# A change to a kernel

A Trainium2 kernel in raw Bass for eight cores. Each change is traced through the code before it is run; then its result is given, and at the end why.

## The inputs

The reference program's inputs, by name, type and shape, before any split over the cores:

~~~text
L0_attn_x: float32 [4, 2048, 2048]
L0_attn_Wq: float32 [2048, 1024]
L0_attn_Wk: float32 [2048, 1024]
L0_attn_Wkg1: float32 [2048, 16]
L0_attn_Wkg2: float32 [16, 1024]
L0_attn_bkg2: float32 [1024]
L0_attn_Wv: float32 [2048, 2048]
L0_attn_Wg: float32 [2048, 2048]
L0_attn_bg: float32 [2048]
L0_attn_Wo: float32 [2048, 2048]
L0_ffn_w_gate: float32 [8192, 2048]
L0_ffn_w_up: float32 [8192, 2048]
L0_ffn_w_down: float32 [2048, 8192]
~~~

## The kernel

This version passes the check below. Parts that the changes do not touch are left out, as marked.

~~~python
import contextlib
import numpy as np
import concourse.bass as bass
import concourse.mybir as mybir
from concourse.bass_utils import run_bass_kernel_spmd
F32 = mybir.dt.float32
BF16 = mybir.dt.bfloat16
FP16 = mybir.dt.float16
FP8 = mybir.dt.float8e4
I8T = mybir.dt.int8
U16 = mybir.dt.uint16
AF = mybir.ActivationFunctionType
OP = mybir.AluOpType
AX = mybir.AxisListType
D = 2048
H = 8
DV = 256
CH = 128
TOK = 1024
NCH = TOK // CH
GA = 512
CPG = GA // CH
NG = TOK // GA
I8 = 8192
EPS = 1e-5
LN16 = float(np.log(16.0))
CW2 = float(1.0 / np.sqrt(2048.0))
CW8 = float(1.0 / np.sqrt(8192.0))
def hadamard(n):
    h = np.array([[1.0]], np.float32)
    while h.shape[0] < n:
        h = np.block([[h, h], [h, -h]])
    return np.ascontiguousarray(h, np.float32)
def tile_cols(w, m=128):
    di, no = w.shape
    t = w.reshape(di // 128, 128, no // m, m).transpose(2, 1, 0, 3)
# ... lines 37 to 43 stand in the diff
    def __init__(self, h, sem):
        self.h, self.sem, self.n, self.last, self.met = h, sem, {}, None, {}
    def __call__(self, instr, sem=None):
        sem = self.sem if sem is None else sem
        self.n[sem.name] = self.n.get(sem.name, 0) + 1
        self.last = (sem, self.n[sem.name])
        instr.then_inc(sem, 1)
        return self.last
    def wait(self):
        if self.last:
            self.h.wait_ge(*self.last)
    def need(self, tok):
        if tok and self.met.get(tok[0].name, 0) < tok[1]:
            self.met[tok[0].name] = tok[1]
            self.h.wait_ge(*tok)
def gate_up_order():
    alone, both = list(range(NS)), list(range(NS, 64))
    steps = [("g", oc, (0,)) for oc in alone] + [("g", oc, (0, 1)) for oc in both]
    for i, b in enumerate(both):
        steps.append(("u", b, (0, 1)))
        steps += [("u", a, (0,)) for a in alone if a * len(both) // NS == i]
    steps.append(("g", 0, (1,)))
    for oc in alone[1:]:
        steps += [("g", oc, (1,)), ("u", oc - 1, (1,))]
    return steps + [("u", NS - 1, (1,))]
STEPS_GU = gate_up_order()
NGU = len(STEPS_GU)
DN1, DNJ, LAST = NGU + 48, NGU + 96, NGU + 106
NSTEP = NGU + 112
def unit_table():
    table, k = [], 0
    for kind, oc, grps in STEPS_GU:
        table.append([(k + i, g) for i, g in enumerate(grps)])
        k += len(grps)
    return table, k
UNITS, NUNIT = unit_table()
LAST_UNIT = [max(k for us in UNITS for k, g in us if g == gg) for gg in range(2)]
FIRST_UP = min(s for s in range(NGU) if STEPS_GU[s][0] == "u")
FIRST_1 = min(s for s in range(NGU) if 1 in STEPS_GU[s][2])
# ... lines 83 to 89 stand in the diff
        self.job, self.of, self.stored, self.nstore, self.nload = None, None, False, 0, 0
class Early:
    def __init__(self, what):
        self.what, self.job, self.stored, self.nstore = what, None, True, 0
class Job:
    def __init__(self, n, what, entry, pos, eng, count, slot, prev):
        self.n, self.what, self.entry, self.pos = n, what, entry, pos
        self.eng, self.count, self.slot, self.prev, self.early = eng, count, slot, prev, None
        self.nth = prev.nth + 1 if prev else 1
        self.col = 64 * (what[0] == "u") + what[1]
def entry_table():
    ents, at_step, jobs, first = [], [], [], {}
    count, last, turn = {"a": 0, "v": 0, "t": 0}, {}, [0]
    sums = iter([(kind, i) for kind in "gud" for i in range(64)])
    sums_left = {"g": 64, "u": 64, "d": 64}
    JOB, COPY, EARLY = 3.0, 0.76, list(range(8)) + list(range(10, 48, 5))
    def add_job(what, entry, eng, slots):
        count[eng] += 1
        slot = slots[turn[0] % len(slots)]
        turn[0] += 1
        jobs.append(Job(len(jobs), what, entry, entry.i if entry else len(ents) - 1, eng, count[eng],
                        slot, last.get(slot)))
        last[slot] = jobs[-1]
    def add_sum(eng, slots):
        what = next(sums)
        sums_left[what[0]] -= 1
        add_job(what, None, eng, slots)
    def add_early(what, slots):
        first[what] = Early(what)
        add_job(what, None, "t", slots)
        jobs[-1].early, first[what].job = first[what], jobs[-1]
    def add(what, step, slots):
        e = Entry(len(ents), what, step)
        ents.append(e)
        if what in first:
            e.of = first[what]
            e.of.stored = True
        else:
            first[what] = e
            add_job(what, e, "t", slots)
            e.job = jobs[-1]
        return e
    for eng in SUMS_ATT:
# ... lines 133 to 139 stand in the diff
        at_step.append(add((kind, oc), s, slots))
        dma = max(dma, pe - 8.0) + (JOB + COPY * (oc < NS) if new else COPY)
        pe = max(pe, dma - 8.0) + 3.45 * len(grps) + (
            0.45 if LAST_1[0] + LEAD[0] <= s < LAST_1[0] + LEAD[0] + 32 else 0.0)
        dma += 0.4 * len(grps) * (kind == "u") + 0.76 * (LAST_1[0] + 2 <= s < LAST_1[0] + 34)
        n = 0
        while n < len(grps) and s >= NS + 2:
            if sums_left["u"] and (dma + JOB <= pe or sums_left["u"] > FIRST_UP - 6 - s):
                add_sum("a", slots)
                dma += JOB
            elif sums_left["d"] and not sums_left["u"] and dma + JOB <= pe:
# ... lines 151 to 157 stand in the diff
            else:
                break
            n += 1
    for s in range(112):
        at_step.append(add(("d", s % 48 if s < 96 else s - 48), NGU + s, (0, 1, 2, 7)))
    ns, nl, ne = [0] * RING, [0] * RING, [0] * 8
    for j in jobs:
        if j.early:
            ne[j.slot] += 1
            j.early.nstore = ne[j.slot]
    for e in ents:
        if e.stored:
            ns[e.slot] += 1
            e.nstore = ns[e.slot]
        if e.of is not None:
            nl[e.slot] += 1
            e.nload = nl[e.slot]
    return ents, at_step, jobs
ENTS, ENT_AT, JOBS = entry_table()
SUMS, FJOBS = JOBS[:len(SUMS_ATT)], JOBS[len(SUMS_ATT):]
def sums_done(kind, eng):
# ... lines 179 to 185 stand in the diff
def copies_after(step):
    return [e for e in ENTS if e.of is not None and ENTS[e.i - RING].step + 1 == step]
STEP_SUM = [None] + [1 + max(s for s in range(NGU) for j in jobs_of_step(s)
# ... lines 189 to 195 stand in the diff
        self.t_stats, self.t_xh, self.t_tr = prep or ([], [], [])
        self.had = [t_had + q for q in range(nq)]
        self.out = [nq + q if q < rot else q - rot for q in range(nq)]
        free = [x for x in range(nq + 4) if x not in self.out]
        free = sorted(free, key=lambda x: (x < nq, x)) if rot < nq else free
        spare, self.M, self.A = free[0], free[1], free[2:4]
        idx, self.pairs = list(self.out), []
        def rec(lo, m):
            nonlocal spare
            if m == 1:
                return
            rec(lo, m // 2)
            rec(lo + m // 2, m // 2)
            for i in range(m // 2):
                a, b = lo + i, lo + m // 2 + i
                sa, sb = idx[a], idx[b]
                self.pairs.append((sa, sb, spare, lo + m - 1, m == nq))
                idx[a], spare = spare, sa
        rec(0, nq)
        self.idx, self.spare = idx, spare
        self.finals = [x for p in self.pairs if p[4] for x in (p[2], p[1])]
        self.free = [spare, self.M] + self.A
# ... lines 218 to 239 left out
        self.t_col = t + (3 if n else 2)
        self.t_bc = t + (4 if n else 3)
        t = self.t_bc
# ... lines 243 to 253 left out
            vb, ab = vfree(t), afree(t)
        self.t_end = t
class Long:
    def __init__(self, n, last, base):
        nq = 16
        self.n, self.nq, self.idx = n, nq, list(range(nq))
        self.t_stats, self.t_xh, self.t_tr, self.pairs = [], [], [], []
        self.spare, self.M, self.A = nq, nq + 1, [nq + 2, nq + 3]
        self.free = [self.spare, self.M] + self.A
        self.b_bc, self.b_q = base
        self.t_load = last + 2
        self.had = [last + LEAD[n - 2] + q for q in range(2 * nq)]
        self.t_abs = [None] * nq
        self.t_max = [None] + [self.had[2 * j + 1] + 1 for j in range(1, nq)]
        self.t_fold = max(self.t_max[-1], STEP_SUM[2]) + 1
        self.t_col = self.t_fold + (3 if n == 2 else 2)
        self.t_bc = self.t_fold + (5 if n == 2 else 3)
        self.t_q = [self.t_bc + i for i in range(nq)]
        self.t_qc = list(self.t_q)
        t = self.t_qc[-1] + 1
        self.t_end = t
XF = [
# ... lines 276 to 283 stand in the diff
x0.t_abs, x0.t_max, x0.t_fold, x0.t_col, x0.t_bc = [None] * 4, [None, -10, -10, -10], -9, -5, -4
# ... lines 285 to 292 stand in the diff
        for g in grps if kind == "u" else ():
            first.setdefault(s + LAG, []).append((g, oc))
            done[g, oc // 4] = s + LAG + 1
    for (g, q), s in sorted(done.items(), key=lambda x: (x[1], x[0])):
        saves.setdefault(s, []).append((g, q))
    u = 48
    for s in range(NSTEP):
        for g, oc in first.get(s, ()):
            unit["first", g, oc] = u
            u += 1
        for x in XF[2:]:
            if s in x.had:
                unit["second", x.n - 2, s - x.had[0]] = u
# ... lines 306 to 314 stand in the diff
    return (u // 4, u % 4) if u < 8 else (2 + u % 2, (u - 8) // 2)
RU, B4, n_ru, n_b4 = {}, {}, 0, 0
for d in range(5):
    for c in range(NCH):
        us = [("v", d, c)] + ([("s", d, 0), ("s", d, 1)] if c == 1 else []) if d < 4 else []
        for u in us + ([("g", d - 1, c)] if d else []):
            RU[u] = n_ru
            n_ru += 1
        bs = [("k", d - 1, c // 2 + 1)] if d and c in (0, 2, 4) else []
        bs += [("k", d, 0)] if d < 4 and c == 6 else []
        for b in bs + ([("o", 2 * (d - 2) + (c - 4) // 2, c % 2)] if d >= 2 and c >= 4 else []):
            B4[b] = n_b4
            n_b4 += 1
for h, vh in ((6, 0), (6, 1), (7, 0), (7, 1)):
    B4[("o", h, vh)] = n_b4
    n_b4 += 1
def pj(g, j):
    return 15 - j if g else j
def build():
    nc = bass.Bass("TRN2", target_bir_lowering=False)
    din = lambda name, shape: nc.dram_tensor(name, shape, F32, kind="ExternalInput").ap()
    x_own = din("x_own", [TOK, D])
# ... lines 337 to 350 left out
    tern_gu = nc.dram_tensor("tern_gu", [2 * NS * 128, D], FP8, kind="Internal").ap()
    tern_d = nc.dram_tensor("tern_d", [64 * 128, D], FP8, kind="Internal").ap()
    hid_d = [nc.dram_tensor(f"hid{g}", [I8, GA], FP16, kind="Internal").ap() for g in range(NG)]
    x1_d = nc.dram_tensor("x1_d", [TOK, D], BF16, kind="Internal").ap()
    top = contextlib.ExitStack()
    RA = lambda name, shape, dt: top.enter_context(nc.sbuf_tensor(name, shape, dt))
    SEM = lambda name: top.enter_context(nc.semaphore(name))
# ... lines 358 to 365 left out
    rstdo = RA("rstdo", [128, 2 * NCH], F32)
# ... lines 367 to 382 left out
    KB = 1024
    O_X, O_R, O_P0, O_K, O_Q0, O_Q1 = 0, 32 * KB, 64 * KB, 96 * KB, 128 * KB, 144 * KB
    O_W, O_M = 160 * KB, 184 * KB
    assert BASE + O_M + 20 * KB <= nc.sbuf_usable_end
# ... lines 387 to 389 left out
    x_res = AT("x_res", [128, NCH, D], BF16, O_X)
# ... lines 391 to 401 left out
    xh_pre = AT("xh_pre", [128, NCH, D], BF16, O_K)
    kp = AT("kp", [128, NCH, 1024], BF16, O_Q0)
# ... lines 404 to 416 left out
    dl = AT("dl", [128, H * NCH], F32, O_M + 19 * KB + 512)
    bso = AT("bso", [128, 2 * NCH, 6], F32, O_M + 18 * KB)
    mvo = AT("mvo", [128, 2 * NCH, 2], F32, O_M + 18 * KB + 512)
    idb_t, mask_t = im_t[:, 0:128], im_t[:, 128:256]
    kq = AT("kq", [128, H, NCH, 2, CH], BF16, O_K)
    o_h = AT("o_h", [128, H, NCH, DV], FP16, O_K)
    wq_s = [AT(f"wq_s{i}", [128, 16, 128], BF16, O_Q0 + 4 * KB * i) for i in range(4)]
    gkln = AT("gkln", [128, 1024], FP16, O_Q1)
    gkc = AT("gkc", [128, NCH, CH], F32, O_Q1 + 2 * KB)
    e1 = [AT(f"e1_{i}", [128, 1024], BF16, O_Q1 + (6, 12)[i] * KB) for i in range(2)]
    e3 = [AT(f"e3_{i}", [128, 1024], BF16, O_Q1 + (8, 14)[i] * KB) for i in range(2)]
    rmask = AT("rmask", [128, NCH, CH], FP16, O_Q1 + 10 * KB)
# ... lines 429 to 432 left out
    v_p = AT("v_p", [128, NCH, 2 * DV], BF16, O_M)
# ... lines 434 to 438 left out
    a_t = [AT(f"a_t{c}", [128, D], FP16, O_M + 4 * KB * c) for c in range(CPG)]
# ... lines 440 to 448 left out
    XQ_DST = [[quad(xq[g], q) for q in range(4)] for g in range(2)] + [
        [SLOTS[2 + g][XF[2 + g].idx[q]].bitcast(BF16) for q in range(16)] for g in range(2)]
    y_t = [[SLOTS[2 + g][XF[2 + g].free[c]] for c in range(CPG)] for g in range(2)]
    late = [SLOTS[2][XF[2].idx[q]] for q in range(16)]
# ... lines 453 to 483 left out
    s_av, s_ar, s_x1 = SEM("attn_var"), SEM("attn_rstd"), SEM("x1_ready")
    s_wab, s_wav = SEM("weight_abs"), SEM("weight_abs_vector")
    s_sr, s_sm, s_sc2 = SEM("stat_red"), SEM("stat_mm"), SEM("stat_scale")
    s_x1s, s_x1l = SEM("x1_saved"), [SEM(f"x1_loaded{i}") for i in range(5)]
# ... lines 488 to 504 left out
    def used(step):
        if step < NGU:
            return s_gu, UNITS[step][-1][0] + 1
        d = step - NGU
        if d % 16 == 15:
            return s_dnb, (d // 16 + 1) * 4
        assert step < LAST
# ... lines 512 to 522 left out
    def wait_job(h, j):
        if j.early:
            h.wait_ge(s_es[j.slot], 16 * j.early.nstore)
        else:
            h.wait_ge({"a": s_wab, "v": s_wav, "t": s_ter}[j.eng], j.count)
# ... lines 528 to 534 left out
    def copy_of(what):
        kind, i = what
# ... lines 537 to 556 left out
    def tensor_program(t):
# ... lines 558 to 643 left out
        for q in range(32):
# ... lines 645 to 649 left out
            elif q == 1:
                t.wait_ge(s_kpe[1], 8)
            for c in range(NCH):
                mm = t.matmul(out=ps[q % 4][:, 0:512], lhsT=xh_pre[:, c, j * 128:(j + 1) * 128],
                              rhs=kp[:, c, half * 512:(half + 1) * 512], start=(c == 0),
                              stop=(c == NCH - 1))
# ... lines 656 to 693 left out
        def bank_free(r):
            if r >= 3:
                t.wait_ge(s_re, r - 2)
            elif r == 0:
# ... lines 698 to 746 left out
        def o_transposes(h, vh):
# ... lines 748 to 750 left out
            for c in range(NCH):
# ... lines 752 to 778 left out
        for d in range(5):
            e, f = d - 1, d - 2
            for c in range(NCH):
# ... lines 782 to 798 left out
        def wo_part(G, u, js):
            cb, ci = wo_order(G, u)
            for j in js:
                mm = t.matmul(out=ps[u % 4][:, 0:512],
                              lhsT=P_T[G][:, pj(G, j), ci * 128:(ci + 1) * 128],
                              rhs=wo_s[cb][:, j, :], start=(j == 0), stop=(j == 15))
            if js[-1] == 15:
                mm.then_inc(s_wm, 1)
        def wo_unit(G, u):
            if G == 0 and u in (4, 8, 9):
                t.wait_ge(s_wo[wo_order(G, u)[0]], 16)
            t.wait_ge(s_we, 16 * G + u - 3)
            wo_part(G, u, range(16))
# ... lines 812 to 815 left out
        for ci in range(CPG):
            wo_part(0, ci, range(12))
# ... lines 818 to 822 left out
        for ci in range(CPG):
            wo_part(0, ci, range(12, 16))
        def weight_sums(n):
            t.wait_ge(s_sr, n + 1)
            t.wait_ge(s_oe, 4 * NCH) if n == 0 else t.wait_ge(s_bcc, 4 if n == 1 or DOWN_FIRST else 5)
# ... lines 828 to 831 left out
        def prep_transposes(x, c):
            t.wait_ge(s_xh, x.n * CPG + c + 1)
            if x.n == 0 and c == 0:
                t.wait_ge(s_b4e, n_b4)
                t.wait_ge(s_tu, 7 * H)
                t.wait_ge(s_oe, 4 * NCH)
# ... lines 838 to 872 left out
        def max_transposes(x):
# ... lines 874 to 876 left out
            t.wait_ge(s_sc2, (1, 1, 3 if DOWN_FIRST else 2, 3)[x.n])
# ... lines 878 to 888 left out
        def beside(step):
            for g, oc in FIRST_AT.get(step, ()):
                first_pass(g, oc, [k for k, gg in UNITS[step - LAG] if gg == g][0])
            for x in XF:
# ... lines 893 to 897 left out
                elif step in x.had:
                    second_pass(x.n - 2, step - x.had[0])
                if step == x.t_col:
                    max_transposes(x)
                if step == x.t_bc:
                    broadcast(x, 0)
                if step == x.t_bc + 1 and x.n < 2:
# ... lines 905 to 910 left out
        def gate_up(step):
            e = ENT_AT[step]
            wait_tile(e)
            for k, g in UNITS[step]:
                t.wait_ge(s_gue, k - 3) if k >= 4 else t.wait_ge(s_we, 29 + k)
                for j in range(16):
                    if j % 4 == 0 and step in (0, FIRST_1):
# ... lines 918 to 921 left out
        def down_part(step, g, tok, bank):
            k4 = (step - NGU) % 16
            w = tq[ENT_AT[step].slot][:].rearrange("p j c -> p (j c)")
# ... lines 925 to 931 left out
        def down(step):
            b, k4 = (step - NGU) // 16, (step - NGU) % 16
            wait_tile(ENT_AT[step])
            if b in (0, 3):
                t.wait_ge(s_xq, 8 + 16 * (b // 3) + k4 + 1)
            for g in range(2) if b == 6 else (b // 3,):
                for tok in range(CPG):
                    if k4 == 0 and b == 0:
                        t.wait_ge(s_gue, NUNIT - 3 + tok)
                    elif k4 == 0 and b != 3:
                        t.wait_ge(s_dev, 4 * (0, 0, 1, 2, 2, 3, 4 + g)[b] + tok + 1)
                    mm = down_part(step, g, tok, tok + 4 * (b in (3, 5) or g and b == 6))
                    if k4 == 15:
                        mm.then_inc(s_dnb, 1)
            if k4 < 15:
                mm.then_inc(s_dn, 1)
        def down_last():
            for g in range(2):
                for tok in range(CPG):
                    for step in range(LAST, NSTEP):
                        if g == 0 and tok == 0:
                            wait_tile(ENT_AT[step])
                        mm = down_part(step, g, tok, 4 * g + tok)
                    mm.then_inc(s_dnb, 1)
        for step in range(WO0 + 4, 0):
            if step == WO0 + 6:
                weight_sums(0)
            beside(step)
            wo_unit(step >= WO1, step - (WO1 if step >= WO1 else WO0))
# ... lines 961 to 967 stand in the diff
    def vector_program(v):
        own = Own(v, own_v)
        for tile in (t1p[0], t1p[1], t1o):
            v.memset(tile[:], 1.0)
        for i, val in enumerate(CVALS):
            ms = v.memset(cst_t[:, i:i + 1], val)
        ms.then_inc(s_set, 1)
        def x_stats(n):
            v.wait_ge(s_xin[n % 2], 16 * (n // 2 + 1))
            if n >= 1:
                own.wait()
            for i in range(4):
                own(v.bn_stats(out=bst[:, 0, 6 * i:6 * i + 6],
                               in_=xin[n % 2][:, i * 512:(i + 1) * 512]))
            own.wait()
            if n >= 2:
                v.wait_ge(s_lx, n - 1)
            own(v.bn_aggr(out=mvx[:, n % 2, :], in_=bst[:, 0, :]), s_lv)
        def x_norm(n):
            v.wait_ge(s_lr, n + 1)
            if n >= 10:
                v.wait_ge(s_xtp, 2 * (n - 1))
# ... lines 990 to 1003 left out
        sums = iter([j for j in SUMS if j.eng == "v"])
# ... lines 1005 to 1060 left out
        for h in range(H):
# ... lines 1062 to 1073 left out
            v.tensor_tensor(out=kq[:, h, :, 0, :], in0=kq[:, h, :, 0, :],
                            in1=e3[h % 2][:].rearrange("p (c f) -> p c f", c=NCH),
# ... lines 1076 to 1133 left out
        def o_aggr(e):
# ... lines 1135 to 1137 left out
            for n in range(2 * NCH):
                own(v.bn_aggr(out=mvo[:, n, :], in_=bso[:, n, :]), s_ov if n == 2 * NCH - 1 else None)
        def o_norm(e, part):
            v.wait_ge(s_or, e + 1)
            for n in range(NCH * part, NCH * part + NCH):
# ... lines 1143 to 1145 left out
                own(i, s_on if n == 2 * NCH - 1 else None)
# ... lines 1147 to 1153 left out
        for d in range(5):
            e, f = d - 1, d - 2
            for c in range(NCH):
# ... lines 1157 to 1165 left out
                    block(e, c // 2 + 1)
                if d < 4 and c == 6:
                    block(d, 0)
                if f >= 0 and c >= 4:
                    gate_o(2 * f + (c - 4) // 2, c % 2)
                if d < 4 and c == 7:
                    state_bf(d, 0)
                if f >= 0 and c == 0:
                    o_stats(f, 7)
                    o_aggr(f)
                if e >= 0:
                    gates(e, c)
                    if c >= 1:
                        o_stats(e, c - 1)
                if f >= 0 and c in (1, 2):
                    o_norm(f, c - 1)
        o_stats(3, 7)
        o_aggr(3)
        o_norm(3, 0)
        o_norm(3, 1)
        for h in (6, 7):
            gate_o(h, 0)
            gate_o(h, 1)
# ... lines 1189 to 1201 stand in the diff
            v.wait_ge(s_xl[G], 16)
            own.need(tok)
            own(v.tensor_tensor(out=x_res[:, 4 * G + ci, :], in0=x_res[:, 4 * G + ci, :], in1=a[:],
                                op=OP.add), s_x1)
        def weight_sums(n):
            lo = 64 * (n == 1)
            v.wait_ge(s_wab, sums_done("gud"[n], "a"))
            v.wait_ge(s_wav, sums_done("gud"[n], "v"))
            if n:
                v.wait_ge(s_sm, n)
            own(v.tensor_reduce(out=sred[:, 0:1], in_=scol[:, lo:lo + 64], axis=AX.X, op=OP.add), s_sr)
        def weight_scales(n):
            col = slice(n, n + 1)
            v.wait_ge(s_sm, n + 1)
            own(v.tensor_scalar(out=s_col[:, col], in0=ps[7][:, 0:1], scalar1=1.0 / (D * I8),
                                scalar2=EPS, op0=OP.mult, op1=OP.max))
            own.wait()
            own(v.tensor_scalar(out=s127[:, col], in0=s_col[:, col], scalar1=1.0 / 127.0,
                                scalar2=None, op0=OP.mult, op1=OP.bypass))
            own(v.reciprocal(out=is_col[:, col], in_=s_col[:, col]), s_sc2)
        weight_sums(0)
        bank7, max16 = ps[7], psh[7]
        written = [{} for _ in XF]
        scaled = [None] * len(XF)
        def clamp(e):
            v.wait_ge(s_wsc, e.job.count)
            wait_slot(v, e)
            if e.i in (2, 4):
                v.wait_ge(s_x1, CPG + e.i // 2)
# ... lines 1231 to 1244 left out
        def xhat(x, c):
# ... lines 1246 to 1248 left out
            v.tensor_scalar(out=xh[c], in0=x_res[:, x.n * CPG + c, :], scalar1=mv[:, c, 0:1],
# ... lines 1250 to 1349 left out
        def final_stats(g, cb, toks):
            for c in toks:
                v.wait_ge(s_dev, (24 if cb == 3 else g * 12 + 4 * cb) + (4 * g if cb == 3 else 0) + c + 1)
                own(v.bn_stats(out=bsty[g][:, c, 6 * cb:6 * cb + 6],
                               in_=y_t[g][c][:, cb * 512:(cb + 1) * 512]))
                if cb == 3:
# ... lines 1356 to 1368 left out
        def beside(step):
            for x in XF:
                for c, at in enumerate(x.t_stats):
                    if at == step:
                        x1_sum(x.n, c)
                        own.wait()
                        stats(x_res[:, x.n * CPG + c, :], c)
# ... lines 1376 to 1388 left out
                if step == x.t_bc + 1 and x.n == 1:
# ... lines 1390 to 1393 left out
        def maxima(step):
            for x in XF[2:]:
# ... lines 1396 to 1398 left out
            for x in XF:
# ... lines 1400 to 1410 left out
        def gate_up(step):
            kind, oc, _ = STEPS_GU[step]
            if step == FIRST_C:
                v.wait_ge(s_x1s, 16 * NCH)
            if step >= FIRST_C and kind == "g" and oc in (0, 8, 16):
                wait_job(v, [j for j in JOBS if j.slot == 3 + oc // 8][-1])
            if step in (FIRST_UP, NGU - 1):
# ... lines 1418 to 1424 left out
                    pending.append((n_gate[0], P, tok))
                    n_gate[0] += 1
                    silu(1)
                else:
                    own.need(silu_at[0])
                    own(v.scalar_tensor_tensor(out=P, in0=ps[k % 4][:, 0:512], scalar=s127[:, 1:2],
                                               in1=P, op0=OP.mult, op1=OP.mult), s_gue)
        for step in range(WO0, 0):
            if step == -10:
                clamp(jobs_of_step(-1)[0].entry)
            beside(step)
            maxima(step)
            if step == WO0 + 7:
                weight_scales(0)
            for i in FIRST_CLAMP.get(step, ()):
                clamp(jobs_of_step(-1)[i].entry)
            wo_stats(int(step >= WO1), step - (WO1 if step >= WO1 else WO0))
        for step in range(NSTEP):
            beside(step)
            if step == 0:
                bcast_copy(XF[0], 1)
                own.wait()
# ... lines 1447 to 1453 stand in the diff
            maxima(step)
            for j in jobs_of_step(step):
                if j.entry:
                    clamp(j.entry)
                elif j.early:
                    clamp_early(j.early)
            if step < NGU:
                continue
            d = step - NGU - 17
            if d >= 0 and d % 16 == 0:
                final_stats(d // 48, d // 16 % 3, range(CPG))
        for g in range(NG):
            for c in range(CPG):
                final_stats(g, 3, (c,))
                final_sum(g, c)
    def scalar_program(s):
        own = Own(s, own_a)
        s.wait_ge(s_set, 1)
        sums = iter([j for j in SUMS if j.eng == "a"])
        def weight_abs(j):
            job_loaded(s, j)
            w = wfb[j.slot][:]
# ... lines 1476 to 1480 left out
        def x_rstd(n):
# ... lines 1482 to 1487 left out
            own(s.activation(out=rstdx[:, n % 2:n % 2 + 1], in_=rstdx[:, n % 2:n % 2 + 1],
                             func=AF.Exp, scale=-0.5), s_lr)
# ... lines 1490 to 1498 left out
        def gate_ln(n, half):
            w = 2 * n + half
            s.wait_ge(s_zm, w + 1)
            own(s.activation(out=ps[6][:, 0:512], in_=ps[6][:, 0:512], func=AF.Exp, scale=-1.0))
# ... lines 1503 to 1507 left out
        def decay(n, half):
# ... lines 1509 to 1512 left out
            elif half == 0 and n >= 2:
                s.wait_ge(s_kpe[0], n - 1)
            s.activation(out=dec_of(n, half)[:], in_=ps[2 + half][:, 0:512], func=AF.Exp,
                         scale=-1.0 / 16.0, bias=-LN16).then_inc(s_dec, 1)
# ... lines 1517 to 1531 left out
        for n in range(8):
# ... lines 1533 to 1547 left out
            elif n >= 3:
# ... lines 1549 to 1561 left out
        def gate_own(h):
# ... lines 1563 to 1567 left out
            for half in range(2):
                own(s.activation(out=ps[4 + half][:, 0:512], in_=ps[4 + half][:, 0:512],
                                 func=AF.Exp, scale=-1.0))
# ... lines 1571 to 1575 left out
        def decays(h):
# ... lines 1577 to 1580 left out
            own(s.activation(out=e1[h % 2][:], in_=flat, func=AF.Exp, scale=-1.0 / 16.0))
            own(s.activation(out=e3[h % 2][:], in_=flat, func=AF.Exp, scale=1.0 / 16.0, bias=-LN16))
            s.activation(out=dl[:, 8 * h:8 * h + 8], in_=gkc[:, :, CH - 1], func=AF.Exp,
                         scale=-1.0 / 16.0).then_inc(s_e, 1)
        for m in range(16):
# ... lines 1586 to 1593 left out
            elif m >= 3 and m not in (6, 10):
# ... lines 1595 to 1611 left out
                s.wait_ge(s_ked, H)
            s.activation(out=P_T[half][:, pj(half, 2 * h + oc), :], in_=ps[r % 3][:, 0:512],
                         func=AF.Sigmoid, bias=bg_c[:, 2 * h + oc:2 * h + oc + 1]
                         ).then_inc(s_sig2, 1)
        def o_rstd(e):
            s.wait_ge(s_ov, e + 1)
            own(s.activation(out=rstdo[:], in_=mvo[:, :, 1], func=AF.Ln, bias=EPS))
            own.wait()
            own(s.activation(out=rstdo[:], in_=rstdo[:], func=AF.Exp, scale=-0.5), s_or)
        for d in range(5):
            e, f = d - 1, d - 2
            for c in range(NCH):
                if e >= 0 and not (d == 4 and c == 7):
                    o_copy(e, c)
                if f >= 0 and c == 1:
                    o_rstd(f)
                if d == 4 and c == 6:
                    o_copy(e, 7)
                if e >= 0:
                    gate_sig(e, c)
                sum_some((1, 2, 1, 1, 1, 2, 1, 0)[c] if 0 < d < 4 else 1 if d == 0 else c < 5)
        o_rstd(3)
        def wo_copy(G, u):
# ... lines 1635 to 1642 stand in the diff
        def wo_rstd(n):
            s.wait_ge(s_av, n + 1)
            col = slice(n % 4, n % 4 + 1)
            own(s.activation(out=rstdw[:, col], in_=mvw[:, col, 1], func=AF.Ln, bias=EPS))
            own.wait()
            own(s.activation(out=rstdw[:, col], in_=rstdw[:, col], func=AF.Exp, scale=-0.5), s_ar)
        bank16 = psh[4:7]
        def scale(j):
            job_loaded(s, j)
            m = "gud".index(j.what[0])
            s.wait_ge(s_sc2, m + 1)
            w = wfb[j.slot][:]
            s.activation(out=w.bitcast(I8T)[:, 0:D], in_=w, func=AF.Copy,
                         scale=is_col[:, m:m + 1]).then_inc(s_wsc, 1)
        def final_rstd(g, c):
            s.wait_ge(s_fv, 4 * g + c + 1)
            r, m = (rstd, rstdw)[g][:, c:c + 1], (mv, mvw)[g][:, c, 1:2]
            own(s.activation(out=r, in_=m, func=AF.Ln, bias=EPS))
            own.wait()
            own(s.activation(out=r, in_=r, func=AF.Exp, scale=-0.5), s_fr)
        def evacuate(g, tok, cb, bank):
            s.activation(out=y_t[g][tok][:, cb * 512:(cb + 1) * 512], in_=ps[bank][:, 0:512],
                         func=AF.Copy, scale=deq8[g][:, tok:tok + 1]).then_inc(s_dev, 1)
        def load_copy(e):
            wait_slot(s, e)
            wait_stored(s, e.of)
            s.dma_start(out=tq[e.slot][:].rearrange("p j c -> p (j c)").bitcast(BF16),
                        in_=copy_of(e.what).bitcast(BF16)).then_inc(s_tl[e.slot], 16)
        def prep_rstd(x, c):
# ... lines 1672 to 1676 left out
            own(s.activation(out=rstd[:, c:c + 1], in_=rstd[:, c:c + 1], func=AF.Exp, scale=-0.5), s_pr)
# ... lines 1678 to 1714 left out
        def beside_first(step):
            for g, oc in FIRST_AT.get(step, ()):
                first_out(g, oc)
            for x in XF:
# ... lines 1719 to 1721 left out
                for c, at in enumerate(x.t_tr):
                    if at == step:
                        transposed(x, c)
                if step in x.had and x.n < 2:
                    hadamard_out(x, step - x.had[0])
                elif step in x.had:
                    second_out(x.n - 2, step - x.had[0])
            for g, q in SAVE_AT.get(step, ()):
                save_hidden(g, q)
        def beside_last(step):
            for x in XF:
                for j in range(x.nq):
                    if x.t_abs[j] == step:
                        absolute(x, j)
                for i in range(x.nq):
                    if x.t_qc[i] == step:
                        widen(x, i)
        for step in range(WO0, 0):
            beside_first(step)
            if step == -12:
                sum_some(1)
            wo_copy(int(step >= WO1), step - (WO1 if step >= WO1 else WO0))
# ... lines 1744 to 1766 stand in the diff
                        s.wait_ge(s_gue, k + 1)
                        if n_gate >= 4:
                            s.wait_ge(s_sg, n_gate - 3)
                        s.activation(out=sig_scr[n_gate % 4][:], in_=P2[g][:, STEPS_GU[step][1], :],
                                     func=AF.Sigmoid).then_inc(s_sig, 1)
                        n_gate += 1
            elif (step - NGU) % 16 == 15 and step < DNJ:
                b = (step - NGU) // 16
                for tok in range(CPG):
# ... lines 1776 to 1783 stand in the diff
        for g in range(NG):
            for tok in range(CPG):
                s.wait_ge(s_dnb, 24 + 4 * g + tok + 1)
                evacuate(g, tok, 3, 4 * g + tok)
                final_rstd(g, tok)
    def gpsimd_program(p):
        p.wait_ge(s_kf, 16)
        p.tensor_copy(out=im_t[:], in_=k_f[:, 0:256]).then_inc(s_kc, 1)
        p.tensor_copy(out=wkg1_t[:].rearrange("p j c -> p (j c)"), in_=k_f[:, 512:768]
                      ).then_inc(s_kc, 1)
        p.tensor_copy(out=UL[:], in_=k_f[:, 256:512]).then_inc(s_kc, 1)
        p.wait_ge(s_kg, 16)
        p.tensor_copy(out=wkg2_t[:], in_=wkg2_f[:]).then_inc(s_kc, 1)
        p.wait_ge(s_kc, 4)
        p.tensor_tensor(out=wkg2_t[64:65, :], in0=wkg2_f[64:65, :], in1=wkg2_t[64:65, :],
                        op=OP.subtract).then_inc(s_kc, 1)
        p.dma_start(out=hi_t[:], in_=c_hf).then_inc(s_hi, 16)
        def load_wq(h):
            if h >= 4:
                p.wait_ge(s_qm, 2 * (h - 4) + 2)
            p.dma_start(out=wq_s[h % 4][:], in_=wq[h * 128:(h + 1) * 128, :].rearrange(
                "p (j c) -> p j c", j=16)).then_inc(s_wq[h % 4], 16)
# ... lines 1806 to 1828 left out
        load_wv(1)
        p.wait_ge(s_rm, RU[("s", 1, 1)] + 1)
        load_wv(2)
        load_wg(2)
        load_wg(3)
        load_wv(3)
        load_wg(4)
        load_wg(5)
        load_wo(1)
        p.wait_ge(s_rm, RU[("s", 3, 1)] + 1)
        load_wo(0)
        load_wg(6)
        load_wg(7)
        p.wait_ge(s_b4, B4[("o", 3, 1)] + 1)
        load_wo(2)
        def load_res(g):
            p.dma_start(out=x_res[:, CPG * g:CPG * (g + 1), :],
                        in_=x_own.rearrange("(c p) f -> p c f", p=128)[:, CPG * g:CPG * (g + 1), :]
                        ).then_inc(s_xl[g], 16)
        p.wait_ge(s_rm, RU[("v", 3, 7)] + 1)
        load_res(0)
        p.wait_ge(s_b4, n_b4)
# ... lines 1851 to 1859 stand in the diff
                p.wait_ge(s_ter, j.count)
                p.dma_start(out=copy_of(e.what), in_=tq[e.slot][:].rearrange("p j c -> p (j c)")
                            ).then_inc(s_st[e.slot], 16)
            elif j.early:
# ... lines 1864 to 1869 stand in the diff
            else:
                p.wait_ge(s_hbe, HB["second", g, 4 * (o - 2)] + 2)
# ... lines 1872 to 1878 stand in the diff
                        load_hidden(x.n - 2, o)
            for j in jobs_of_step(step):
                store_tile(j)
    def sync_program(y):
        def load_x(n):
            c = x_chunk(n)
            if n >= 2:
                y.wait_ge(s_lx, n - 1)
            src = x_pre if n < 8 else x_own
            y.dma_start(out=xin[n % 2][:], in_=src[c * 128:(c + 1) * 128, :]
                        ).then_inc(s_xin[n % 2], 16)
        src = {"g": wgt, "u": wut, "d": wdt}
        seen = set()
        def load_job(j):
            if j.prev:
                wait_job(y, j.prev)
            elif j.slot < 3:
                y.wait_ge(s_wk[(j.slot + 3) % 2], (j.slot + 3) // 2 + 1)
            if j.slot not in seen and 3 <= j.slot < 7:
                y.wait_ge(s_x1s, 16 * NCH)
                y.wait_ge(s_xh, 8)
            if j.slot not in seen and j.slot == 7:
# ... lines 1901 to 1903 left out
            kind, i = j.what
# ... lines 1905 to 1935 left out
            load_x(n)
            for _ in range(2 if n == 12 else 3):
                load_job(JOBS[njob])
                njob += 1
        while njob < len(SUMS):
            load_job(JOBS[njob])
            njob += 1
        while njob < len(JOBS):
            load_job(JOBS[njob])
            njob += 1
        def load_x1(g, c):
            r = (g * CPG + c) * 128
            y.dma_start(out=x1_t[g][c], in_=x1_d[r:r + 128, :]).then_inc(s_x1l[g * (1 + c)], 16)
        def store_y(g, c):
            r = (g * CPG + c) * 128
            for h in range(2):
                y.wait_ge(s_fo, (g * CPG + c) * 2 + h + 1)
                y.dma_start(out=y_out[r:r + 128, h * 1024:(h + 1) * 1024], in_=out_t[4 * g + c][h]
                            ).then_inc(s_yst[c % 2], 16)
        y.wait_ge(s_x1s, 16 * NCH)
        y.wait_ge(s_ter, JOBS[-1].count)
        for c in range(CPG):
# ... lines 1958 to 1964 stand in the diff
        for c in range(CPG):
            store_y(1, c)
        for i in range(2):
            y.wait_ge(s_yst[i], 32 * CPG)
    with top:
        block = top.enter_context(nc.Block())
        block.tensor(tensor_program)
        block.vector(vector_program)
        block.scalar(scalar_program)
        block.gpsimd(gpsimd_program)
        block.sync(sync_program)
    return nc
_NC_CACHE = {}
def stage_shared(inp):
    f = lambda a: np.ascontiguousarray(np.asarray(a, dtype=np.float32))
    jj, ii = np.meshgrid(np.arange(128), np.arange(128), indexing="ij")
    eye = np.eye(128, dtype=np.float32)
    had = hadamard(128) * np.float32(HS)
    after = (jj > ii).astype(np.float32)
    bias = f(inp["L0_attn_bkg2"]).reshape(1, 1024)
    wkg2 = np.zeros((65, 1024), np.float32)
    wkg2[0:16] = f(inp["L0_attn_Wkg2"])
# ... lines 1987 to 2034 left out
~~~

## The check

Each version is built for the chip and then run in the instruction-level simulator with its race detector on. The run must end, and the outputs must be finite and agree with the reference within bounds. A version can fail by a data race, a semaphore race, a deadlock, NaN or inf, wrong values, a read of memory that it has not written, or a refusal by the build. The simulator fills memory that was never written with NaN and refuses most reads of bytes that still belong to an earlier tile.

## Change 1, to the kernel above

~~~diff
--- before.py
+++ after.py
@@ -37,7 +37,7 @@
     return np.ascontiguousarray(t.reshape(no // m * 128, di // 128 * m))
 HS = 0.125
 WO0, WO1 = -32, -16
-NS = 26
+NS = 28
 RING = 6
 SUMS_ATT = "av" * 5 + "v" * 14 + "a" * (10 + 8 + 40 + 10)
 class Own:
@@ -83,7 +83,7 @@
 FIRST_C = max(s for s in range(NGU) if 0 in STEPS_GU[s][2]) + 1
 LAG = 3
 LAST_1 = [FIRST_C - 1 + LAG, NGU - 1 + LAG]
-LEAD = [8, 6]
+LEAD = [10, 6]
 class Entry:
     def __init__(self, i, what, step):
         self.i, self.slot, self.what, self.step = i, i % RING, what, step
@@ -133,7 +133,7 @@
         add_sum(eng, (0, 1, 2))
     pe, dma, nd, sd = 0.0, 0.0, 0, None
     for s, (kind, oc, grps) in enumerate(STEPS_GU):
-        slots = (0, 1, 2, 3, 4, 5) if 10 <= s < FIRST_C - 2 else (0, 1, 2)
+        slots = (0, 1, 2, 3, 4, 5) if 13 <= s < FIRST_C - 2 else (0, 1, 2)
         if FIRST_C - 2 <= s < FIRST_C + 24:
             slots = (0, 1, 2, 4, 5) if s < FIRST_C + 8 else (0, 1, 2, 5)
         new = (kind, oc) not in first
@@ -151,7 +151,7 @@
                 add_sum("a", slots)
                 dma += JOB
                 sd = s
-            elif nd < len(EARLY) and sd and not sums_left["d"] and s > sd + 3 and dma + JOB + COPY <= pe:
+            elif nd < len(EARLY) and sd and not sums_left["d"] and s > sd + 5 and dma + JOB + COPY <= pe:
                 add_early(("d", EARLY[nd]), slots)
                 nd += 1
                 dma += JOB + COPY
@@ -179,7 +179,7 @@
     return max([j.count for j in JOBS if j.eng == eng != "t" and
                 "gud".index(j.what[0]) <= "gud".index(kind)], default=0)
 def upto(step):
-    return ENT_AT[min(max(step + 3, min(step + 5, 12)), NSTEP - 1)].i + 1
+    return ENT_AT[min(max(step + 3, min(step + 6, 13)), NSTEP - 1)].i + 1
 def jobs_of_step(step):
     lo = upto(step - 1) if step > -1 else 0
     return [j for j in FJOBS if lo <= j.pos < upto(step)]
@@ -189,7 +189,7 @@
                              if j.eng != "t" and j.what[0] == kind) for kind in "ud"]
 for m in (1, 2):
     assert min(s for s in range(NSTEP) for j in jobs_of_step(s)
-               if j.what[0] == "gud"[m] and j.eng == "t") > STEP_SUM[m] + 1
+               if j.what[0] == "gud"[m] and j.eng == "t") > STEP_SUM[m] + 3
 class Transform:
     def __init__(self, n, nq, rot, t_had, vfree, afree, base, prep=None, lag=1):
         self.n, self.nq = n, nq
@@ -276,8 +276,8 @@
     Transform(0, 4, 4, -13, lambda t: 9.0, lambda t: 9.0, (8, 0, 0, 0, 0, 0),
               ([-22 + 2 * c for c in range(4)], [-21 + 2 * c for c in range(4)],
                [-20 + 2 * c for c in range(4)]), 0),
-    Transform(1, 4, 4, 6, lambda t: 2.0, lambda t: 1.7, (32, 4, 0, 0, 2, 4),
-              ([-12, -3, -2, 0], [1, 1, 2, 3], [2, 3, 4, 5])),
+    Transform(1, 4, 4, 9, lambda t: 2.0, lambda t: 1.7, (32, 4, 0, 0, 2, 4),
+              ([-12, -3, -2, 1], [0, 2, 3, 4], [4, 6, 7, 8])),
     Long(2, LAST_1[0], (4, 8)),
     Long(3, LAST_1[1], (5, 24))]
 x0 = XF[0]
@@ -285,8 +285,9 @@
 x0.t_q, x0.t_qc = [-7] * 4, [-4, -3, -2, -1]
 VCOL, VBC = [x.t_col for x in XF], [x.t_bc for x in XF]
 VCOL[0], VBC[0] = -8, -7
-FIRST_SCALE = {-11: [0], -10: [1], -7: [2], -6: [3], -1: [4]}
-FIRST_CLAMP = {-9: [1], -6: [2, 3], -1: [4]}
+FIRST_SCALE = {-11: [0], -10: [1], -7: [2], -6: [3], -1: [4, 5]}
+FIRST_CLAMP = {-9: [1], -6: [2, 3], -1: [4, 5]}
+A_OF = (0, 1, 3, 2)
 def pass_table():
     first, saves, unit, done = {}, {}, {}, {}
     for s, (kind, oc, grps) in enumerate(STEPS_GU):
@@ -306,9 +307,9 @@
                 u += 2
     return first, saves, unit
 FIRST_AT, SAVE_AT, HB = pass_table()
-assert XF[0].t_end <= 0 and XF[1].t_end < FIRST_1 and STEP_SUM[1] > XF[1].t_bc + 2
-DOWN_FIRST = STEP_SUM[2] + 2 < XF[2].t_col
-assert DOWN_FIRST or XF[2].t_bc + 2 < STEP_SUM[2] and STEP_SUM[2] + 2 < NGU
+assert XF[0].t_end <= 0 and XF[1].t_end <= FIRST_1 and STEP_SUM[1] > XF[1].t_bc + 2
+DOWN_FIRST = STEP_SUM[2] + 4 < XF[2].t_col
+assert DOWN_FIRST or XF[2].t_bc + 2 < STEP_SUM[2] and STEP_SUM[2] + 4 < NGU
 def wo_order(G, u):
     if G:
         return u % 4, u // 4
@@ -961,7 +962,7 @@
         for step in range(LAST):
             beside(step)
             for n in (1, 2):
-                if step == STEP_SUM[n] + 1:
+                if step == STEP_SUM[n] + 3:
                     weight_sums(n)
             gate_up(step) if step < NGU else down(step)
         down_last()
@@ -1189,13 +1190,13 @@
         def wo_stats(G, u):
             cb, ci = wo_order(G, u)
             v.wait_ge(s_we, 16 * G + u + 1)
-            a = a_t[ci]
+            a = a_t[A_OF[ci] if G else ci]
             own(v.bn_stats(out=bstw[:, ci, 6 * cb:6 * cb + 6], in_=a[:, cb * 512:(cb + 1) * 512]))
             if cb == 3:
                 own.wait()
                 own(v.bn_aggr(out=mvw[:, ci, :], in_=bstw[:, ci, :]), s_av)
         def x1_sum(G, ci):
-            a = a_t[ci]
+            a = a_t[A_OF[ci] if G else ci]
             v.wait_ge(s_ar, 4 * G + ci + 1)
             tok = own(v.tensor_scalar(out=a[:], in0=a[:], scalar1=mvw[:, ci, 0:1],
                                       scalar2=rstdw[:, ci:ci + 1], op0=OP.subtract, op1=OP.mult))
@@ -1447,7 +1448,7 @@
             for n in (1, 2):
                 if step == STEP_SUM[n]:
                     weight_sums(n)
-                if step == STEP_SUM[n] + 1:
+                if step == STEP_SUM[n] + 3:
                     weight_scales(n)
             if step < NGU:
                 gate_up(step)
@@ -1635,8 +1636,8 @@
             cb, ci = wo_order(G, u)
             s.wait_ge(s_wm, 16 * G + u + 1)
             if G and cb == 0:
-                s.wait_ge(s_x1, ci + 1)
-            s.activation(out=a_t[ci][:, cb * 512:(cb + 1) * 512],
+                s.wait_ge(s_x1, A_OF[ci] + 1)
+            s.activation(out=a_t[A_OF[ci] if G else ci][:, cb * 512:(cb + 1) * 512],
                          in_=ps[u % 4][:, 0:512], func=AF.Copy).then_inc(s_we, 1)
             if cb == 3 and (G == 0 or ci == 0):
                 wo_rstd(4 * G + ci)
@@ -1744,23 +1745,27 @@
             if step < -13 and step % 2:
                 sum_some(1)
             beside_last(step)
+            if step in (-6, -1):
+                wo_rstd(4 + (1 if step == -6 else 2))
             for i in FIRST_SCALE.get(step, ()):
                 scale(jobs_of_step(-1)[i])
-            if step in (-6, -1):
-                wo_rstd(4 + (1 if step == -6 else 2))
         n_gate = 0
         for step in range(NSTEP):
+            for e in copies_after(step):
+                load_copy(e)
             if step == 0:
+                for j in jobs_of_step(0):
+                    scale(j)
                 wo_rstd(4 + 3)
             beside_first(step)
-            for j in jobs_of_step(step):
+            for j in jobs_of_step(step) if step else ():
                 if j.entry:
                     scale(j)
                 elif j.eng == "a":
                     weight_abs(j)
             if step == 0:
                 prep_rstd(XF[1], 3)
-                s.wait_ge(s_x1, 7)
+                s.wait_ge(s_x1, NCH)
             if step < NGU:
                 if STEPS_GU[step][0] == "g":
                     for k, g in UNITS[step]:
@@ -1776,8 +1781,6 @@
                     s.wait_ge(s_dnb, b * 4 + tok + 1)
                     evacuate(b // 3, tok, b % 3, tok + 4 * (b in (3, 5)))
             beside_last(step)
-            for e in copies_after(step):
-                load_copy(e)
             for j in jobs_of_step(step):
                 if j.early:
                     scale(j)
@@ -1851,9 +1854,6 @@
         load_wo(3)
         p.wait_ge(s_rm, n_ru)
         load_res(1)
-        for c in range(NCH):
-            p.wait_ge(s_x1, c + 1)
-            p.dma_start(out=x1_d[c * 128:(c + 1) * 128, :], in_=x_res[:, c, :]).then_inc(s_x1s, 16)
         def store_tile(j):
             e = j.entry
             if e and e.stored:
@@ -1864,6 +1864,12 @@
                 p.wait_ge(s_ter, j.count)
                 p.dma_start(out=copy_of(j.what), in_=early_tile(j.early)
                             ).then_inc(s_es[j.slot], 16)
+        for c in range(NCH):
+            p.wait_ge(s_x1, c + 1)
+            p.dma_start(out=x1_d[c * 128:(c + 1) * 128, :], in_=x_res[:, c, :]).then_inc(s_x1s, 16)
+            if CPG <= c < CPG + 3:
+                for j in jobs_of_step(-1)[2 * (c - CPG):2 * (c - CPG) + 2]:
+                    store_tile(j)
         def load_hidden(g, o):
             if o < 2:
                 p.wait_ge(s_hst[g], 16 * 16)
@@ -1872,7 +1878,7 @@
             p.dma_start(out=P2[g][:, 8 * o:8 * o + 8, :],
                         in_=hid_d[g].rearrange("(p t) f -> p t f", t=64)[:, 8 * o:8 * o + 8, :]
                         ).then_inc(s_hld[o], 16)
-        for step in range(-1, NSTEP):
+        for step in range(NSTEP):
             for x in XF[2:]:
                 for o in range(8):
                     if step == (x.t_load if o < 2 else x.had[4 * (o - 2)] + 2):
@@ -1958,7 +1964,7 @@
             load_x1(0, c)
         for c in range(CPG):
             store_y(0, c)
-            if c == 2:
+            if c == 1:
                 y.wait_ge(s_dnb, 24 + CPG)
                 for c1 in range(CPG):
                     load_x1(1, c1)
~~~

### Trace

1. Hunks in order.
- `NS` 26→28, `LEAD[0]` 8→10: step table, `tern_gu` rows, hidden-pass timing.
- Slots 3–5 of `wfb` from entry step 13, not 10; early down jobs from `sd + 6`.
- `upto`: one more entry ahead at the start, `tq` ring of 6.
- The weight-sum assert, `weight_sums` (tensor) and `weight_scales` go from `STEP_SUM + 1` to `+ 3`, bank 7.
- `XF[1]`: Hadamard at 9, stats `[-12,-3,-2,1]`, xhat `[0,2,3,4]`, transposes `[4,6,7,8]`.
- `FIRST_SCALE`/`FIRST_CLAMP`: job 5 at -1. `A_OF` permutes `a_t` for G=1; waits on `s_x1`.
- Scalar: `wo_rstd` ahead of `scale`, step-0 scales first, `s_x1` wait 7→8, `load_copy` at step start.
- Gpsimd: x1 stores interleaved with the first tile stores. Sync: `load_x1(1, ..)` after c==1.

2. Step table. Group 0 occupies 28+36+36+28 = 128 steps, so `FIRST_C` = 128. Group 1 alone adds 1+54+1 = 56, so `NGU` = 184. `FIRST_1` = 28, `FIRST_UP` = 64, `LAST_1[0]` = 130. In `a * 36 // 28`, a=27 gives 34 < 36, so every up step is placed once. `tern_gu` has `2 * NS * 128` rows and grows with NS.

3. Assertions. `XF[1]` had t_end at most 25 with t_had 6; shifting by 3 gives at most 28, and the assert is now `<= FIRST_1`. Its cost loop is left out, but its parameters shift uniformly. For up sums, `SUMS_ATT` holds 92 jobs, so 36 remain; the clause `sums_left["u"] > FIRST_UP - 6 - s` drains them by s=58, handled at step 55, so `STEP_SUM[1]` is at most 56. The first up entry is 64, handled at 61 > 59. For down, the last sum at sd gives `STEP_SUM[2]` = sd-2; the first early job at sd+6 or later is handled at sd+3 or later, above sd+1. Both hold.

4. `upto`. upto(-1) = `ENT_AT[5].i + 1` = 6, so six jobs; upto(0)=7, upto(7)=14, upto(8..10)=14, upto(11)=15. Sums start at s ≥ 30, so none fall among the first jobs. Job 5 is scaled and clamped at -1, which matches. Job 6 belongs to step 0 and is scaled at the top of that step; the later loop uses `if step else ()`, so it is not scaled twice.

5. Does clamping entry 6 at vector step 0 deadlock? Slot 0 needs tensor step 0 finished. Tensor step 0 needs tile 0, `s_we` ≥ 29 (scalar copy u=12, step -4) and the group-0 inputs from steps ≤ -1. None comes from vector step 0 or later. Entry 0 must presumably also be stored (`wait_slot`'s body is left out); gpsimd now stores jobs 0 and 1 after c=4, needing only `s_x1` ≥ 5, at vector step -12. Had the stores followed all eight x1 stores, `s_x1` = 8 from vector step 1 would have closed a cycle; the new order removes it.

6. Gpsimd trips: c=4 stores jobs 0,1 (clamped -10, -9); c=5 jobs 2,3 (clamped -6); c=6 jobs 4,5 (clamped -1); c=7 waits `s_x1` 8. All six are covered and the main loop starts at step 0, so no store is lost or doubled.

7. Scalar step 0 now waits `s_x1` ≥ NCH, met only at vector step 1. Does vector need scalar first? Vector step 0 needs `scale(6)`, issued before the wait; vector step 1 `x1_sum(1,3)` needs `s_ar` ≥ 8 from `wo_rstd(7)`, also earlier, which needs `s_av` 8 from vector -1. `beside(1)` precedes the clamp of entry 7. The first gate leaves one pending under `silu(1)`, whose body is left out but whose argument keeps a lag. Thus scalar is released. Whether lines 1719–1721 exclude c=3 by its index or by step cannot be seen; the explicit `prep_rstd(XF[1], 3)` remains at step 0.

8. Steps 1 to 7: vector step s clamps entry s+6 after tensor step s. Tensor's `prep_transposes` at 4, 6, 7, 8 need xhat from 0, 2, 3, 4, always earlier. `used(7)` for entry 13 therefore has no backward edge. Afterwards the lead falls to 3.

9. Loads. Entries below 13 use slots 0–2: job 5 follows job 2 (clamped -6), job 6 follows job 3 (-6), job 12 follows job 9 (vector step 3). First uses of slots 3–5 wait `s_x1s` 128 and `s_xh` 8, met from vector steps 1 and 4; entry 13 is needed at step 7. No cycle.

10. `A_OF`. G=1 ci=2 writes `a_t[3]` after `s_x1` ≥ 4, ci=3 writes `a_t[2]` after ≥ 3; these counts are exactly G=0's last uses. Statistics and `x1_sum` read through the same map. `clamp` of entries 2 and 4 waits 5 and 6, tied to `a_t[0]` and `a_t[1]`, which the map leaves alone. The sigmoid scratch's wait of 7 fitted `a_t[2]`, now last read by ci=3, count 8; the new wait is 8. The remaining overlays are left out, but `a_t[3]` is freed earlier than before.

11. `wo_rstd(6)` at -1 needs `s_av` 7 (vector -5). Vector -2 waits its `s_ar` 7; scalar ahead of it needs no later vector work: `scale(5)` now comes after `wo_rstd`. The order 4,5,6,7 stays.

12. `load_copy` at the start of step s waits for tensor s-1. Tensor s-1 uses scalar work of steps ≤ s-1, all issued by then; for the down part, evacuations happen at steps ≡ 15, and tensor step 32 needs only those of step 15. The entry is loaded about five steps before use. `copies_after(0)` is empty. The last entries refer to step `NGU + 105` < `LAST`, so the assert in `used` holds.

13. Bank 7 at `STEP_SUM + 3`: vector waits `s_sm` n+1; tensor waits `s_sr` and `s_bcc`; the max transposes wait on `s_sc2`. Scales of kind m begin after +3 and wait `s_sc2` m+1. The semaphores, not the step number, order it.

14. Hidden pass: `had` for group 0 is 140 to 171; quantising starts near 176–178, before step 184. P2 overlay: gates 24–27 fall on slot 6, which no job uses, and slots 3–5 are waited at oc 0, 8, 16.

15. `load_x1(1, ..)` after `store_y(0, 1)` still waits `s_dnb` ≥ 28. If `x1_t[1]` shared bytes with `x1_t[0]`, c=3 would have been exposed already at c==2; the placement of those bytes is left out. Semaphores `s_x1l[1..4]` are one per load.

16. Weighing: no printed line yields a fault. The riskiest new access is the clamp of entry 6 into slot 0 at vector step 0 together with scalar's `s_x1` ≥ 8; the early `scale(j)` loop and the interleaved `store_tile` close it. Residual risk lies in unseen overlays and cost loops. The forecast is a pass.

Verdict before the run: it passes the check (chance of passing: 80 in 100).

### Result

The version passed the check. It also gave the right result on a Trainium2 chip.

## Why change 1 passed

A near version deadlocked:

~~~text
DeadlockException: Deadlock detected!
simulate(): machine quiescent with 5 timeline(s) still parked — deadlock:
  Core 0: DVE waits for PL, PL waits for DVE.
  Core 0: DVE is stuck at I-13778 (EventSemaphore, just before kernel.py:1232): tern_stored0 (Sem205) is 0 and must be >= 16. PL I-19168 (DMACopy, kernel.py:1864) would add 16, but comes 3 instructions after I-19165, where PL is stuck; 14 more instructions would add to it.
  Core 0: PL is stuck at I-19165 (EventSemaphore, just before kernel.py:1859): x1_ready (Sem180) is 7 and must be >= 8. DVE I-13784 (TensorTensor, kernel.py:1205) would add 1, but comes 6 instructions after I-13778, where DVE is stuck.
[cut]
~~~

From that version to this one:

~~~diff
--- before.py
+++ after.py
@@ -1855,7 +1855,4 @@
         p.wait_ge(s_rm, n_ru)
         load_res(1)
-        for c in range(NCH):
-            p.wait_ge(s_x1, c + 1)
-            p.dma_start(out=x1_d[c * 128:(c + 1) * 128, :], in_=x_res[:, c, :]).then_inc(s_x1s, 16)
         def store_tile(j):
             e = j.entry
@@ -1868,4 +1865,10 @@
                 p.dma_start(out=copy_of(j.what), in_=early_tile(j.early)
                             ).then_inc(s_es[j.slot], 16)
+        for c in range(NCH):
+            p.wait_ge(s_x1, c + 1)
+            p.dma_start(out=x1_d[c * 128:(c + 1) * 128, :], in_=x_res[:, c, :]).then_inc(s_x1s, 16)
+            if CPG <= c < CPG + 3:
+                for j in jobs_of_step(-1)[2 * (c - CPG):2 * (c - CPG) + 2]:
+                    store_tile(j)
         def load_hidden(g, o):
             if o < 2:
@@ -1876,5 +1879,5 @@
                         in_=hid_d[g].rearrange("(p t) f -> p t f", t=64)[:, 8 * o:8 * o + 8, :]
                         ).then_inc(s_hld[o], 16)
-        for step in range(-1, NSTEP):
+        for step in range(NSTEP):
             for x in XF[2:]:
                 for o in range(8):
~~~

The place most easily broken is vector step 0. `upto(0)` now reaches `ENT_AT[6]`, so `clamp` of entry 6 runs there. Entry 6 takes slot 0 of the ring of 6 and must wait until entry 0 has been stored. `XF[1]`'s last stats moved from step 0 to 1, so `x1_sum(1, 3)`, which brings `s_x1` to 8, now comes after that clamp on the vector stream. Before the change `upto(0)` ended at entry 5, and `x1_sum(1, 3)` ran at step 0, ahead of entry 6's clamp at step 1.

The near version kept the eight x1 stores ahead of every tile store. Its message shows the cycle: DVE stuck with `tern_stored0` at 0 of 16, PL stuck with `x1_ready` at 7 of 8, and the adder of each behind the other's wait. The PL adder, I-19168, comes 3 instructions after the stuck I-19165.

This version calls `store_tile` inside the loop, under `if CPG <= c < CPG + 3`. Jobs 0 and 1 go out after c=4, which needs only `s_x1` of 5 (vector step -12) and their clamps at -10 and -9. Jobs 4 and 5 go out after c=6, before the wait for 8. `range(NSTEP)` keeps them from being stored twice. The rule, that a stuck wait holds everything later in its stream, comes from the message; the order comes from the code.

The trace in hindsight. The forecast was right. Step 5 decided it: it named the cycle that eight x1 stores ahead of the tile stores would close, which the near version's message confirms; step 6 checked the new order trip by trip.

Step 12 is false in "tensor step 32 needs only those of step 15". There b is 2, so the wait is `4 * 1 + tok + 1`, counts 5 to 8, which the evacuations at down step 31 raise. Those are issued before the next step's `load_copy`, so its conclusion stands.

Steps 5 (`wait_slot`), 7 (`silu`, the omitted `prep_rstd` lines), 10 and 14 (overlays) and 15 (`x1_t` placement) rested partly on left-out lines. The message confirms the slot wait; the passes show no failure from the others.

To carry over. When a change clamps ring entries further ahead and also moves a producer later, check on each in-order stream whether the store that frees the reused slot stands behind a wait on that producer.
